# A change to a kernel

A Trainium2 kernel in Tile. Each change is traced through the code before it is run; then its result is given, and at the end why.

## The inputs

From the reference program:

~~~python
kernel_name = 'mk_gps_d1_gnn_r8_2c2545'
~~~

The reference program's inputs, by name, type and shape:

~~~text
x: float32 [6250, 256]
src: int32 [106250]
dst: int32 [106250]
L0_gnn_W0_0: float32 [256, 512]
L0_gnn_b0_0: float32 [512]
L0_gnn_W1_0: float32 [256, 512]
L0_gnn_b1_0: float32 [512]
L0_gnn_W0_1: float32 [512, 256]
L0_gnn_b0_1: float32 [256]
L0_gnn_W1_1: float32 [512, 256]
L0_gnn_b1_1: float32 [256]
L0_mix_Wq: float32 [256, 256]
L0_mix_bq: float32 [256]
L0_mix_Wk: float32 [256, 256]
L0_mix_bk: float32 [256]
L0_mix_Wv: float32 [256, 256]
L0_mix_bv: float32 [256]
L0_mix_Wfc: float32 [256, 256]
L0_mix_bfc: float32 [256]
L0_ffn_Wg: float32 [256, 8]
L0_ffn_bg: float32 [8]
L0_ffn_bias: float32 [8]
L0_ffn_W1: float32 [8, 256, 512]
L0_ffn_b1: float32 [8, 512]
L0_ffn_W2: float32 [8, 512, 256]
L0_ffn_b2: float32 [8, 256]
~~~

## The kernel

This version passes the check below. Parts that the changes do not touch are left out, as marked.

~~~python
from contextlib import ExitStack
import concourse.bass as bass
import concourse.tile as tile
from concourse import mybir
from concourse.masks import make_identity
from concourse._compat import with_exitstack
F32 = mybir.dt.float32
F32R = mybir.dt.float32r
BF16 = mybir.dt.bfloat16
I32 = mybir.dt.int32
AF = mybir.ActivationFunctionType
OP = mybir.AluOpType
AX = mybir.AxisListType
ENG = mybir.EngineType
PSUM = bass.MemoryType.PSUM
DRAM = bass.MemoryType.DRAM
P = 128
T = 4
Q = 19
STEP = 25
BIG = 4096
CAP = 64
EPS = 1e-5
LOWEST = -3.4028234663852886e38
def bcast_rows(ap, n):
    return bass.AP(tensor=ap.tensor, offset=ap.offset, ap=[[0, P], [1, n]])
@with_exitstack
def tile_gps_layer(ctx: ExitStack, tc: tile.TileContext, a, out):
    nc = tc.nc
    x, src, dst = a["x"], a["src"], a["dst"]
    N, D = x.shape
    E = src.shape[0]
    F = a["W0_0"].shape[1]
    NE, _, FE = a["W1e"].shape
    DC, FC, EC = D // P, F // P, FE // P
    H = 8
    DK = D // H
    NB = -(-(N + 1) // P)
    NGRP = -(-NB // T)
    J = NB + 1
    SPAN = NB * P + P
    TILES = (2 * N) // P + NE
    BLANK = NE * SPAN
    NOWHERE, NONE = 2 ** 13, 2 ** 16
    W = D + 1
    GW = (0, W)
    def rows_of(b):
        return min(P, N - b * P)
    def blocks(g):
        return range(g * T, min(NB, g * T + T))
    def load_rows(tiles, bs, queue):
        whole = [b for b in bs if rows_of(b) == P]
        if whole:
            queue.dma_start(
                tiles[:, :len(whole)],
                x[whole[0] * P:(whole[-1] + 1) * P, :].rearrange("(t p) d -> p t d", p=P))
        for i, b in enumerate(bs):
            if (r := rows_of(b)) < P:
                nc.vector.memset(tiles[:, i], 0.0)
                if r > 0:
                    queue.dma_start(tiles[:r, i], x[b * P:b * P + r, :])
    const = ctx.enter_context(tc.tile_pool(name="const", bufs=1))
    dram = ctx.enter_context(tc.tile_pool(name="dram", bufs=1, space=DRAM))
    xnT_d = dram.tile([P, DC, NB * P], F32, name="xnT_d")
    btab = dram.tile([NB * P, D], F32, name="btab")
    rdeg_d = dram.tile([NB * P], F32, name="rdeg_d")
    adjd = dram.tile([NGRP, P, NB, T * P], BF16, name="adjd")
    b1row = dram.tile([NE * FE], F32, name="b1row")
    ybuf = dram.tile([TILES * P, D], F32, name="ybuf")
    tab = dram.tile([NB * P, W], F32, name="tab")
    corr = dram.tile([(NB + 1) * P, W], F32, name="corr")
    ident = const.tile([P, P], F32, name="ident")
    make_identity(nc, ident)
    ones = const.tile([P, P], F32, name="ones")
    nc.vector.memset(ones, 1.0)
    onesb = const.tile([P, P], BF16, name="onesb")
    nc.vector.memset(onesb, 1.0)
    eps = const.tile([P, 1], F32, name="eps")
    nc.vector.memset(eps, EPS)
    jmp = const.tile([P, P], I32, name="jmp")
    nc.gpsimd.iota(jmp, pattern=[[1, P]], base=0, channel_multiplier=-1)
    after = const.tile([P, P], BF16, name="after")
    nc.vector.tensor_scalar(after, jmp, 0.0, None, op0=OP.is_gt)
    before = const.tile([P, P], F32, name="before")
    nc.vector.tensor_scalar(before, jmp, 0.0, None, op0=OP.is_lt)
    spool_ctx = tc.tile_pool(name="sent", bufs=1, side="right")
    spool = spool_ctx.__enter__()
    sent = spool.tile([P, NB, 2, D], F32R, name="sent")
    ppool_ctx = tc.tile_pool(name="place", bufs=1, side="right")
    ppool = ppool_ctx.__enter__()
    iota_i = ppool.tile([P, P], I32, name="iota_i")
    nc.gpsimd.iota(iota_i, pattern=[[1, P]], base=0, channel_multiplier=0)
    iota1 = ppool.tile([P, P], BF16, name="iota1")
    nc.vector.tensor_scalar(iota1, iota_i, 1.0, None, op0=OP.add)
    place = ppool.tile([P, NB, J, 2], BF16, name="place")
    iota2 = ppool.tile([P, P, 2], BF16, name="iota2")
    nc.vector.tensor_copy(iota2, iota1[:, :, None].to_broadcast([P, P, 2]))
    deg = const.tile([P, NB], F32, name="deg")
    rdeg = const.tile([P, NB], F32, name="rdeg")
    misfit = const.tile([1, 1], I32, name="misfit")
    wmix = const.tile([P, DC, D], F32, name="wmix")
    bsumb = const.tile([P, D], F32, name="bsumb")
    with ExitStack() as p1:
        w1 = p1.enter_context(tc.tile_pool(name="wmix", bufs=1))
        pr = p1.enter_context(tc.tile_pool(name="pr", bufs=3, space=PSUM))
        pl_ = p1.enter_context(tc.tile_pool(name="pl", bufs=2, space=PSUM))
        pt1 = p1.enter_context(tc.tile_pool(name="pt1", bufs=2, space=PSUM))
        pgm = p1.enter_context(tc.tile_pool(name="pgm", bufs=1, space=PSUM))
        NP = -(-NB // 2)
        full = max(d for d in range(1, P + 1) if E % d == 0)
        PER = E // full
        CS = PER // STEP
        with ExitStack() as samples:
            sp = samples.enter_context(tc.tile_pool(name="samples", bufs=1))
            dsts = sp.tile([P, PER], I32, name="dsts")
            nc.sync.dma_start(dsts[:full], dst.rearrange("(p k) -> p k", k=PER))
            smf = sp.tile([P, CS], F32, name="smf")
            nc.vector.tensor_copy(smf[:full], dsts[:full].rearrange("p (c s) -> p c s", s=STEP)[:, :, 0])
            edge_i = sp.tile([P, NB], I32, name="edge_i")
            nc.gpsimd.iota(edge_i, pattern=[[P, NB]], base=0, channel_multiplier=0)
            edge = sp.tile([P, NB], F32, name="edge")
            nc.vector.tensor_copy(edge, edge_i)
            less = sp.tile([P, NB, CS], F32, name="less")
            nc.vector.tensor_tensor(less[:full], smf[:full, None, :].to_broadcast([full, NB, CS]),
                                    edge[:full, :, None].to_broadcast([full, NB, CS]), op=OP.is_lt)
            cnt = sp.tile([P, NB], F32, name="cnt")
            nc.vector.tensor_reduce(cnt[:full], less[:full], AX.X, OP.add)
            pb = pt1.tile([P, 512], F32, name="tp")
            nc.tensor.matmul(pb[:1, :NB], ones[:full, :1], cnt[:full], start=True, stop=True)
            begin_f = sp.tile([1, NB], F32, name="begin_f")
            nc.vector.tensor_scalar(begin_f, pb[:1, :NB], -1.0, float(STEP), op0=OP.add, op1=OP.mult)
            begin = w1.tile([1, NB], I32, name="begin")
            nc.vector.tensor_scalar(begin, begin_f, 0.0, float(E - Q * P), op0=OP.max, op1=OP.min)
            row_i = sp.tile([P, NP, Q, 2], I32, name="row_i")
            nc.gpsimd.iota(row_i, pattern=[[2, NP], [0, Q], [1, 2]], base=0, channel_multiplier=0)
            row = w1.tile([P, NP, Q, 2], BF16, name="row")
            nc.vector.tensor_copy(row, row_i)
            bsum = bsumb[:1]
            rowb = sp.tile([1, 3, D], F32, name="rowb")
# ... lines 140 to 142 left out
        wk = p1.enter_context(tc.tile_pool(name="work1", bufs=2))
        sm = p1.enter_context(tc.tile_pool(name="small", bufs=2))
        jdx_i = w1.tile([P, J, 2], I32, name="jdx_i")
        nc.gpsimd.iota(jdx_i, pattern=[[1, J], [0, 2]], base=64, channel_multiplier=0)
        jdx = w1.tile([P, J, 2], BF16, name="jdx")
        nc.vector.tensor_copy(jdx, jdx_i)
        mark = w1.tile([P, P], BF16, name="mark")
        nc.vector.tensor_scalar(mark, jmp, 0.0, float(BIG), op0=OP.is_equal, op1=OP.mult)
        nc.vector.tensor_add(mark, mark, after)
        wkv = w1.tile([P, DC, 2 * D], F32, name="wkv")
        nc.scalar.dma_start(wkv, a["WkvT"].rearrange("(c p) f -> p c f", p=P))
        bkv = w1.tile([1, 2 * D], F32, name="bkv")
        nc.scalar.dma_start(bkv, a["bkv"].rearrange("(o f) -> o f", o=1))
        wq = w1.tile([P, DC, D], F32, name="wq")
        nc.scalar.dma_start(wq, a["Wq"].rearrange("(c p) f -> p c f", p=P))
        wfc = w1.tile([P, DC, D], F32, name="wfc")
        nc.scalar.dma_start(wfc, a["WfcT"].rearrange("(c p) f -> p c f", p=P))
        bq = w1.tile([P, DC], F32, name="bq")
        nc.scalar.dma_start(bq, a["bq"])
        XB = 2
        xns = [w1.tile([P, T, W], F32, name=f"xn{k}") for k in range(XB)]
        for xn in xns:
            nc.vector.memset(xn[:, :, D:], 1.0)
        fits = w1.tile([P, NP, Q, 2], BF16, name="fits")
        gram = pgm.tile([P, 512], F32, name="gram")
# ... lines 168 to 170 left out
        eds = w1.tile([P, NP, 2, 2, Q], I32, name="eds")
        if NB % 2:
            nc.vector.memset(eds[:, NP - 1, :, 1], 0)
        p1.enter_context(tc.manual_schedule(engines={ENG.PE, ENG.DVE, ENG.Activation, ENG.SP}))
        def load_nodes(g):
            load_rows(xns[g % XB][:, :, :D], blocks(g), nc.sync)
        def nodes(g):
# ... lines 178 to 180 left out
            st = wk.tile([P, T, nc.vector.BN_STATS_DIM], F32, name="st")
            mv = wk.tile([P, T, nc.vector.BN_AGGR_DIM], F32, name="mv")
# ... lines 183 to 188 left out
            sd = wk.tile([P, T], F32, name="sd")
            rs = wk.tile([P, T], F32, name="rs")
            off = wk.tile([P, T], F32, name="off")
# ... lines 192 to 205 left out
            xnT = wk.tile([P, DC, T * P], F32, name="xnT", bufs=1)
            for c in range(DC):
                tp = pt1.tile([P, T * P], F32, name="tp")
# ... lines 209 to 226 left out
        def load_edges(n):
            for _, w in zip(range(n), windows):
                at = nc.sync.value_load(begin[0:1, w:w + 1], min_val=0, max_val=E - Q * P)
                for k, e in enumerate((dst, src)):
                    nc.sync.dma_start(eds[:, w // 2, k, w % 2],
                                      e[bass.ds(at, Q * P)].rearrange("(p q) -> p q", q=Q))
        PB, PK = 2, 4
        NBAT = -(-NP // PB)
        facts, hots, ranks = {}, {}, {}
        def pairs(b, size):
            return slice(b * size, min(NP, b * size + size))
        def edges(k):
# ... lines 239 to 241 left out
            tmp = sm.tile([P, PK, 2, 2, Q], I32, name="tmp", bufs=1)
            blk = sm.tile([P, PK, 2, Q, 2], BF16, name="blk", bufs=1)
            loc = sm.tile([P, PK, 2, Q, 2], BF16, name="loc", bufs=1)
# ... lines 245 to 251 left out
            def flat(t):
                return t.rearrange("p a q r -> p a (q r)")
            def tile_(name, dt=BF16, **kw):
                return flat(sm.tile([P, PK, Q, 2], dt, name=name, **kw)[:, :n])
# ... lines 256 to 273 left out
            key = sm.tile([P, PK, Q, 2], BF16, name="key")
# ... lines 275 to 277 left out
            pay = sm.tile([P, PK, 2, Q, 2], BF16, name="pay")
# ... lines 279 to 286 left out
        def of_batch(b):
            k, i = divmod(b, PK // PB)
            n = min(PB, NP - b * PB)
            key, pay, *rest = facts[k]
            s = slice(i * PB, i * PB + n)
            return n, key[:, s], pay[:, s], *(t[:, s] for t in rest)
        QS = [(q, min(Q, q + 4)) for q in range(0, Q, 4)]
        def rank_of(b, m):
            hot, sofar = hots[b]
            i, (q0, q1) = m // len(QS), QS[m % len(QS)]
            pp = pr.tile([P, 4, J * 2], F32, name="rk")
# ... lines 298 to 308 left out
        def count(b):
            n, key, *_ = of_batch(b)
            hot = wk.tile([P, PB, Q, J, 2], BF16, name="hot")
# ... lines 312 to 317 left out
            sofar = wk.tile([P, PB, Q // 2, J * 2], BF16, name="sofar")
# ... lines 319 to 327 left out
        def assign(b):
            n, key, pay, mask, own, base = of_batch(b)
            hot, _ = hots[b]
            rank = sm.tile([P, PB, Q, 2], F32, name="rank")
# ... lines 332 to 337 left out
            def flat(t):
                return t.rearrange("p a q r -> p a (q r)")
            rk = flat(rank[:, :n])
            room = sm.tile([P, PB, Q, 2], F32, name="room")
# ... lines 342 to 349 left out
            slot = sm.tile([P, PB, Q, 2], BF16, name="slot")
            nc.vector.tensor_mul(flat(slot[:, :n]), rk, flat(fit))
            yield
            for i in range(n):
                routes = []
                for q0, q1 in QS:
                    nq = q1 - q0
                    route = wk.tile([P, 4, P, 2], BF16, name="route", bufs=7)
# ... lines 358 to 363 left out
                for q0, q1 in ((0, 8), (8, Q)):
                    carry = wk.tile([P, Q - 8, 2, J, 2], BF16, name="carry", bufs=3)
# ... lines 366 to 372 left out
                pl = pl_.tile([P, 2, 2, J], F32, name="rt")
# ... lines 374 to 391 left out
        def mixing():
# ... lines 393 to 405 left out
            tp = pt1.tile([P, 512], F32, name="tp")
# ... lines 407 to 410 left out
            tp = pt1.tile([P, 512], F32, name="tp")
# ... lines 412 to 416 left out
            for i in range(DC):
                pm = pt1.tile([P, 512], F32, name="tp")
# ... lines 419 to 423 left out
            pm = pt1.tile([P, 512], F32, name="tp")
# ... lines 425 to 436 left out
            for c in range(DC):
                cs = slice(c * P, (c + 1) * P)
                vs = slice(D + c * P, D + (c + 1) * P)
                pm = pt1.tile([P, 512], F32, name="tp")
# ... lines 441 to 443 left out
                nc.tensor.matmul(pm[:, :P], plain[:, vs], bkv[:, cs], start=False, stop=False)
                nc.tensor.matmul(pm[:, :P], bkv[:, vs], biased[:, cs], start=False, stop=True)
                for h in range(P // DK):
                    s = slice(h * DK, (h + 1) * DK)
# ... lines 448 to 450 left out
            for c in range(DC):
                pm = pt1.tile([P, 512], F32, name="tp")
                nc.tensor.matmul(pm[:, :D], vk[:, c, :], wfc[:, c, :], start=True, stop=True)
                nc.scalar.copy(m1[:, c, :], pm[:, :D])
                yield
            yield
            for i in range(DC):
                pm = pt1.tile([P, 512], F32, name="tp")
# ... lines 459 to 463 left out
            pm = pt1.tile([P, 512], F32, name="tp")
# ... lines 465 to 471 left out
            pm = pt1.tile([P, 512], F32, name="tp")
            nc.tensor.matmul(pm[:, :D], ones[:1, :], bsum, start=True, stop=True)
            nc.scalar.copy(bsumb, pm[:, :D])
        def chained(*parts):
            for part in parts:
                yield from part
        EARLY = 2
# ... lines 479 to 488 left out
        load_edges(PK * 2)
        left = chained(*(nodes(g) for g in range(EARLY, NGRP)), mixing())
        per_round = -(-(NGRP - EARLY) * 26 // max(1, NBAT - 2))
        for b in range(NBAT):
            ahead_ = count(b + 1) if b + 1 < NBAT else iter(())
            k = b // (PK // PB) + 1
            more = edges(k) if b % (PK // PB) == 0 and k * PK < NP else iter(())
            next(ahead_, None)
            next(more, None)
# ... lines 498 to 511 left out
        kept = w1.tile([P, 1], F32, name="kept")
        nc.vector.tensor_reduce(kept, fits.rearrange("p a q r -> p (a q r)"), AX.X, OP.add)
        pm = pt1.tile([P, 512], F32, name="tp")
        nc.tensor.matmul(pm[:1, :1], ones[:, :1], kept, start=True, stop=True)
        nc.vector.tensor_scalar(misfit, pm[:1, :1], float(E), None, op0=OP.not_equal)
    wpool_ctx = tc.tile_pool(name="wgnn", bufs=1)
    wpool = wpool_ctx.__enter__()
    weights = {}
    for name in ("W0_0", "W1_0", "W0_1", "W1_1"):
        k, f = a[name].shape
        weights[name] = wpool.tile([P, k // P, f], F32, name="w" + name)
        nc.gpsimd.dma_start(weights[name], a[name].rearrange("(c p) f -> p c f", p=P))
    bh2 = wpool.tile([P, 2, FC], F32, name="bh2")
    nc.gpsimd.dma_start(bh2, a["bh"])
    bh = wpool.tile([P, FC], F32, name="bh")
    nc.gpsimd.tensor_add(bh, bh2[:, 0], bh2[:, 1])
    apool_ctx = tc.tile_pool(name="agg", bufs=1)
    apool = apool_ctx.__enter__()
    aggT = apool.tile([P, DC, NB * P], F32, name="aggT")
    degp = apool.tile([P, NB, NGRP], F32, name="degp")
    def products(pg, sums, adj, g, j):
        n = len(blocks(g))
        if j == 0:
            sums[g] = [pg.tile([P, T * P], F32, name=f"sum{c}") for c in range(DC)]
        for c in range(DC):
            for k in range(2):
                nc.tensor.matmul(sums[g][c][:, :n * P], sent[:, j, k, c * P:(c + 1) * P],
                                 adj[:, :n * P], start=(j == 0 and k == 0),
                                 stop=(j == NB - 1 and k == 1))
    steps = [(g, j) for g in range(NGRP) for j in range(NB)]
    def aggregate():
        with ExitStack() as s:
            hp = s.enter_context(tc.tile_pool(name="hots", bufs=4))
            ap = s.enter_context(tc.tile_pool(name="adj", bufs=4))
            pa = s.enter_context(tc.tile_pool(name="pa", bufs=4, space=PSUM))
            pg = s.enter_context(tc.tile_pool(name="pg", bufs=2, space=PSUM))
            s.enter_context(tc.manual_schedule(engines={ENG.PE, ENG.DVE, ENG.Activation}))
            hots, adjs, sums = {}, {}, {}
            def one_hots(t):
                g, j = steps[t]
                bs = blocks(g)
                n = len(bs)
                def compared(m, v0):
                    oh = hp.tile([P, m, P, 2], BF16, name=f"oh{m}")
                    nc.vector.tensor_tensor(
                        oh, iota2[:, None].to_broadcast([P, m, P, 2]),
                        place[:, j, v0:v0 + m, None, :].to_broadcast([P, m, P, 2]), op=OP.is_equal)
                    return oh
                hots[t] = (compared(n, bs[0]), compared(1, NB) if j in bs else None)
            def adjacency(t):
                g, j = steps[t]
                n = len(blocks(g))
                pt = pa.tile([P, T * P], F32, name="pt")
                oh, rest = hots.pop(t)
                for k, i in enumerate(blocks(g)):
                    cols = pt[:, k * P:(k + 1) * P]
                    if i == j:
                        todo = [(o, r) for o in (oh[:, k], rest[:, 0]) for r in range(2)]
                    else:
                        todo = [(oh[:, k], int(j > i))]
                    for m, (o, r) in enumerate(todo):
                        nc.tensor.matmul(cols, o[:, :, r], o[:, :, 1 - r], start=(m == 0),
                                         stop=(m + 1 == len(todo)))
                adj = ap.tile([P, T * P], F32R, name="adj")
                nc.scalar.activation(adj[:, :n * P], pt[:, :n * P], AF.Copy,
                                     accum_out=degp[:, j, g:g + 1])
                adjs[t] = adj
            def keep(t):
                g, j = steps[t]
                n = len(blocks(g))
                kept = ap.tile([P, T * P], BF16, name="kept")
                nc.vector.tensor_copy(kept[:, :n * P], adjs[t][:, :n * P].bitcast(F32))
                nc.sync.dma_start(adjd[g, :, j, :n * P], kept[:, :n * P])
            AH, AB = 3, 2
            for t in range(len(steps) + AH):
                if t < len(steps):
                    one_hots(t)
                if 0 <= t - AH + AB < len(steps):
                    adjacency(t - AH + AB)
                if t >= AH:
                    g, j = steps[t - AH]
                    keep(t - AH)
                    products(pg, sums, adjs.pop(t - AH), g, j)
                    if j == NB - 1:
                        n = len(blocks(g))
                        cols = slice(g * T * P, (g * T + n) * P)
                        nc.vector.tensor_copy(aggT[:, 0, cols], sums[g][0][:, :n * P])
                        nc.scalar.copy(aggT[:, 1, cols], sums[g][1][:, :n * P])
    def aggregate_any(first_conv):
        CE = E // P
        with tc.If(nc.values_load(misfit[0:1, 0:1], min_val=0, max_val=1) == 1), ExitStack() as s:
            wk = s.enter_context(tc.tile_pool(name="any", bufs=1))
            pp = s.enter_context(tc.tile_pool(name="pany", bufs=1, space=PSUM))
            zero = wk.tile([P, W], F32, name="zero")
            nc.vector.memset(zero, 0.0)
            for b in range(NB + 1):
                nc.sync.dma_start(corr[b * P:(b + 1) * P, :], zero)
            for b in range(NB):
                v = wk.tile([P, W], F32, name="v")
# ... lines 611 to 613 left out
                if r > 0:
                    nc.vector.tensor_add(v[:r, :D], sent[:r, b, 0].bitcast(F32),
                                         sent[:r, b, 1].bitcast(F32))
                nc.sync.dma_start(tab[b * P:(b + 1) * P, :], v)
            spare = wk.tile([P, 1], F32, name="spare")
            sp_i = wk.tile([P, 1], I32, name="sp_i")
            nc.gpsimd.iota(sp_i, pattern=[[0, 1]], base=NB * P, channel_multiplier=1)
            nc.vector.tensor_copy(spare, sp_i)
            def column(load):
                for k in range(2):
                    ix = wk.tile([P, 2], I32, name="ix")
                    load(ix, k)
                    rowsv = wk.tile([P, W], F32, name="rowsv")
                    nc.gpsimd.indirect_dma_start(
                        out=rowsv, out_offset=None, in_=tab,
                        in_offset=bass.IndirectOffsetOnAxis(ap=ix[:, 1:2], axis=0))
                    to = wk.tile([P, 1], F32, name="to")
                    nc.vector.tensor_copy(to, ix[:, 0:1])
                    dg = wk.tile([P, P], F32, name="dg")
                    nc.vector.tensor_scalar(dg, ident, to, None, op0=OP.mult)
                    pt = pp.tile([P, P], F32, name="pt")
                    nc.tensor.matmul(pt, ones, dg, start=True, stop=True)
                    same = wk.tile([P, P], F32, name="same")
                    nc.vector.tensor_scalar(same, pt, to, None, op0=OP.is_equal)
                    pm = pp.tile([P, W], F32, name="pm")
                    nc.tensor.matmul(pm, same, rowsv, start=True, stop=True)
                    earlier = wk.tile([P, P], F32, name="earlier")
                    nc.vector.tensor_mul(earlier, same, before)
                    seen = wk.tile([P, 1], F32, name="seen")
                    nc.vector.tensor_reduce(seen, earlier, AX.X, OP.max)
                    at = wk.tile([P, 1], F32, name="at")
# ... lines 645 to 647 left out
                    at_i = wk.tile([P, 1], I32, name="at_i")
                    nc.vector.tensor_copy(at_i, at)
                    cur = wk.tile([P, W], F32, name="cur")
                    nc.gpsimd.indirect_dma_start(
                        out=cur, out_offset=None, in_=corr,
                        in_offset=bass.IndirectOffsetOnAxis(ap=at_i, axis=0))
                    nc.vector.tensor_add(cur, cur, pm)
                    nc.gpsimd.indirect_dma_start(
                        out=corr, out_offset=bass.IndirectOffsetOnAxis(ap=at_i, axis=0),
                        in_=cur, in_offset=None)
            def full_column(c):
                def load(ix, k):
                    for m, e in enumerate((dst, src) if k == 0 else (src, dst)):
                        nc.sync.dma_start(ix[:, m:m + 1],
                                          e[bass.ds(c * P, P)].rearrange("(p o) -> p o", o=1))
                return load
            with tc.For_i(0, CE, 1) as c:
                column(full_column(c))
            if E % P:
                def load(ix, k):
                    nc.vector.memset(ix, N)
                    for m, e in enumerate((dst, src) if k == 0 else (src, dst)):
                        nc.sync.dma_start(ix[:E % P, m:m + 1],
                                          e[CE * P:].rearrange("(p o) -> p o", o=1))
                column(load)
            for b in range(NB):
                v = wk.tile([P, W], F32, name="v2")
                nc.sync.dma_start(v, corr[b * P:(b + 1) * P, :])
                if first_conv:
                    for c in range(DC):
                        pt = pp.tile([P, P], F32, name="pt")
# ... lines 679 to 681 left out
                else:
                    base = wk.tile([P, D], F32, name="base")
                    nc.sync.dma_start(base, btab[b * P:(b + 1) * P, :])
                    nc.vector.scalar_tensor_tensor(base, v[:, :D], rdeg[:, b:b + 1], base,
                                                   op0=OP.mult, op1=OP.add)
                    nc.sync.dma_start(btab[b * P:(b + 1) * P, :], base)
            if not first_conv:
                nc.vector.memset(rdeg, 0.0)
    aggregate()
    nc.vector.tensor_reduce(deg, degp, AX.X, OP.add)
    aggregate_any(True)
    ppool_ctx.__exit__(None, None, None)
    JL = 7
    lp_ctx = tc.tile_pool(name="reload", bufs=2, side="right")
    lp = lp_ctx.__enter__()
    loaded = {}
    def reload(t):
        g, j = steps[t]
        n = len(blocks(g))
        many = lp.tile([P, JL, T * P], BF16, name="many")
        nc.sync.dma_start(many[:, :, :n * P], adjd[g, :, j:j + JL, :n * P])
        loaded[g, j] = many
    with ExitStack() as p2:
        wk = p2.enter_context(tc.tile_pool(name="work2", bufs=2))
        ph = p2.enter_context(tc.tile_pool(name="ph", bufs=4, space=PSUM))
        py = p2.enter_context(tc.tile_pool(name="py", bufs=2, space=PSUM))
        p2.enter_context(tc.manual_schedule(engines={ENG.PE, ENG.DVE, ENG.Activation, ENG.SP}))
        w = weights
        loads = {}
        def load_group(g):
            bs = blocks(g)
            cols = slice(bs[0] * P, (bs[-1] + 1) * P)
            xnT = wk.tile([P, DC, T * P], F32, name="xnT2")
            nc.sync.dma_start(xnT[:, :, :len(bs) * P], xnT_d[:, :, cols])
            loads[g] = xnT
        load_group(0)
        nc.vector.tensor_scalar(rdeg, deg, 1.0, None, op0=OP.max)
        nc.vector.reciprocal(rdeg, rdeg)
        pd = py.tile([P, 512], F32, name="pz")
        nc.tensor.transpose(pd[:NB, :P], rdeg, ident)
        rdT = wk.tile([P, T * P], F32, name="hT0", bufs=1)[:NB, :P]
        nc.vector.tensor_copy(rdT, pd[:NB, :P])
        nc.sync.dma_start(rdeg_d.rearrange("(b p) -> b p", p=P), rdT)
        for g in range(NGRP):
            bs = blocks(g)
            n = len(bs)
            cols = slice(bs[0] * P, (bs[-1] + 1) * P)
            xnT = loads.pop(g)
            rd = wk.tile([P, T * P], F32, name="rd", bufs=1)
            nc.sync.dma_start(rd[:, :n * P], bcast_rows(rdeg_d[cols], n * P))
            bt = wk.tile([P, T, D], F32, name="bt", bufs=1)
            load_rows(bt, bs, nc.sync)
            if g + 1 < NGRP:
                load_group(g + 1)
            pm = [ph.tile([P, 512], F32, name="mm") for _ in range(FC)]
            for f in range(FC):
                for c in range(DC):
                    nc.tensor.matmul(pm[f][:, :n * P], w["W0_0"][:, c, f * P:(f + 1) * P],
                                     xnT[:, c, :n * P], start=(c == 0), stop=False)
            for c in range(DC):
# ... lines 742 to 744 left out
            hT = [wk.tile([P, T * P], F32, name=f"hT{f}", bufs=1) for f in range(FC)]
            for f in range(FC):
                for c in range(DC):
                    nc.tensor.matmul(pm[f][:, :n * P], w["W1_0"][:, c, f * P:(f + 1) * P],
                                     aggT[:, c, cols], start=False, stop=(c == DC - 1))
                nc.scalar.activation(hT[f][:, :n * P], pm[f][:, :n * P], AF.Relu, bias=bh[:, f:f + 1])
            for i, b in enumerate(bs):
                ts = slice(i * P, (i + 1) * P)
                pb = py.tile([P, 512], F32, name="pb")
# ... lines 754 to 756 left out
                for f in range(FC):
                    nc.tensor.matmul(pb[:, :D], hT[f][:, ts], w["W0_1"][:, f, :], start=False,
                                     stop=(f == FC - 1))
                nc.vector.tensor_add(bt[:, i], bt[:, i], pb[:, :D])
                pz = py.tile([P, 512], F32, name="pz")
                for f in range(FC):
                    nc.tensor.matmul(pz[:, :D], hT[f][:, ts], w["W1_1"][:, f, :], start=(f == 0),
                                     stop=(f == FC - 1))
                nc.scalar.copy(sent[:, b, 0], pz[:, :D])
                nc.vector.tensor_sub(sent[:, b, 1], pz[:, :D], sent[:, b, 0].bitcast(F32))
            nc.sync.dma_start(btab[cols, :].rearrange("(t p) d -> p t d", p=P), bt[:, :n])
            if g == 1:
                for t in range(0, 2 * JL, JL):
# ... lines 770 to 773 left out
    WT, OTHER, SUM, SD, MEAN, R = range(D, D + 6)
    lists = dram.tile([BLANK + P, R], F32, name="lists")
    sync = mybir.DependencyInfo(mybir.DependencyClass.Sync, mybir.DependencyReason.DATA)
    gc = ctx.enter_context(tc.tile_pool(name="gate", bufs=1))
    wg = gc.tile([P, DC, NE], F32, name="wg")
    nc.sync.dma_start(wg, a["Wg"].rearrange("(c p) e -> p c e", p=P))
    bg2 = gc.tile([P, 2, NE], F32, name="bg2")
    nc.sync.dma_start(bg2, bcast_rows(a["bgate"], 2 * NE).rearrange("p (k e) -> p k e", e=NE))
    bg = gc.tile([P, NE], F32, name="bg")
    nc.vector.tensor_add(bg, bg2[:, 0], bg2[:, 1])
    first = gc.tile([P, T, NE], F32, name="first")
    for e in range(NE):
        nc.vector.memset(first[:, :, e], float(NE - e))
    lowest = gc.tile([P, T, NE], F32, name="lowest")
    nc.vector.memset(lowest, LOWEST)
    home_i = gc.tile([P, NE], I32, name="home_i")
    nc.gpsimd.iota(home_i, pattern=[[SPAN, NE]], base=0, channel_multiplier=0)
    home = gc.tile([P, NE], F32, name="home")
    nc.vector.tensor_copy(home, home_i)
    tok_i = gc.tile([P, NB], I32, name="tok_i")
    nc.gpsimd.iota(tok_i, pattern=[[P, NB]], base=0, channel_multiplier=1)
    tok = gc.tile([P, NB], F32, name="tok")
    nc.vector.tensor_copy(tok, tok_i)
    blank = gc.tile([P, R], F32, name="blank")
    nc.vector.memset(blank, 0.0)
    nc.vector.memset(blank[:, OTHER:OTHER + 1], float(NONE))
    nc.vector.memset(blank[:, SUM:SUM + 1], float(NOWHERE))
    nc.sync.dma_start(lists[BLANK:, :], blank)
    ahead = gc.tile([P, NB + 1, NE], BF16, name="ahead")
    nc.vector.memset(ahead[:, 0], 0.0)
    plan = gc.tile([1, 2, P], I32, name="plan")
    ends = gc.tile([1, NE], I32, name="ends")
    shift = gc.tile([P, NE], F32, name="shift")
    we1 = ctx.enter_context(tc.tile_pool(name="wexp1", bufs=1))
    w1e = we1.tile([P, NE, DC, FE], F32, name="w1e")
    b1c = we1.tile([P, NE, FE], F32, name="b1c")
    listed = []
    with ExitStack() as p3:
        wk = p3.enter_context(tc.tile_pool(name="work3", bufs=2))
        ap = p3.enter_context(tc.tile_pool(name="adj2", bufs=5))
        pg = p3.enter_context(tc.tile_pool(name="pg2", bufs=2, space=PSUM))
        ps = p3.enter_context(tc.tile_pool(name="ps3", bufs=2, space=PSUM))
        py = p3.enter_context(tc.tile_pool(name="py3", bufs=2, space=PSUM))
        p3.enter_context(tc.manual_schedule(engines={ENG.PE, ENG.DVE, ENG.Activation}))
        adjs, sums = {}, {}
        def widen(t):
            g, j = steps[t]
            n = len(blocks(g))
            adj = ap.tile([P, T * P], F32R, name="adj2")
            from_ = loaded[g, j - j % JL][:, j % JL, :n * P]
            if t % 2:
                nc.scalar.copy(adj[:, :n * P], from_)
            else:
                nc.vector.tensor_copy(adj[:, :n * P], from_)
            adjs[t] = adj
        def gate(g):
            bs = blocks(g)
            n = len(bs)
            bt = wk.tile([P, T, D], F32, name="bt3")
            nc.sync.dma_start(
                bt[:, :n], btab[bs[0] * P:(bs[-1] + 1) * P, :].rearrange("(t p) d -> p t d", p=P))
            agT = wk.tile([P, DC, T * P], F32, name="agT", bufs=1)
            nc.vector.tensor_copy(agT[:, 0, :n * P], sums[g][0][:, :n * P])
            nc.scalar.copy(agT[:, 1, :n * P], sums[g][1][:, :n * P])
            yield
            yield
            st = wk.tile([P, T, nc.vector.BN_STATS_DIM], F32, name="st3")
            mv = wk.tile([P, T, nc.vector.BN_AGGR_DIM], F32, name="mv3")
            sd = wk.tile([P, T], F32, name="sd3")
            rs = wk.tile([P, T], F32, name="rs3")
            for i, b in enumerate(bs):
                pt = py.tile([P, 512], F32, name="py")
# ... lines 846 to 857 left out
            rows = wk.tile([P, T, 2, R], F32, name="rows", bufs=1)
            for i in range(n):
                nc.vector.tensor_scalar(rows[:, i, 0, :D], bt[:, i], mv[:, i, 0:1], rs[:, i:i + 1],
                                        op0=OP.subtract, op1=OP.mult)
                yield
            nc.gpsimd.tensor_copy(rows[:, :n, 1, :D], rows[:, :n, 0, :D])
            nc.gpsimd.tensor_copy(rows[:, :n, :, SD], sd[:, :n, None].to_broadcast([P, n, 2]))
            nc.gpsimd.tensor_copy(rows[:, :n, :, MEAN], mv[:, :n, 0:1].to_broadcast([P, n, 2]))
            yield
            yT = wk.tile([P, DC, T * P], F32, name="yT", bufs=1)
            for c in range(DC):
                tp = ps.tile([P, T * P], F32, name="tp")
# ... lines 870 to 875 left out
            lg = wk.tile([P, T, NE], F32, name="lg")
            pl = py.tile([P, 512], F32, name="py")
# ... lines 878 to 884 left out
            top = wk.tile([P, 2, T], F32, name="top")
            rank = wk.tile([P, 2, T], F32, name="rank")
            pick = wk.tile([P, 2, T, NE], F32, name="pick")
            l2 = wk.tile([P, T, NE], F32, name="l2")
            nc.vector.tensor_copy(l2[:, :n], lg[:, :n])
            for k in range(2):
# ... lines 891 to 894 left out
                yield
                nc.vector.tensor_mul(pk, pk, first[:, :n])
                nc.vector.tensor_reduce(rank[:, k, :n], pk, AX.X, OP.max)
                yield
                nc.vector.tensor_tensor(pk, first[:, :n],
                                        rank[:, k, :n, None].to_broadcast([P, n, NE]),
                                        op=OP.is_equal)
# ... lines 902 to 904 left out
            gw = wk.tile([P, 2, T], F32, name="gw")
            ex = wk.tile([P, T], F32, name="ex")
            nc.vector.tensor_sub(ex[:, :n], top[:, 1, :n], top[:, 0, :n])
            nc.scalar.activation(ex[:, :n], ex[:, :n], AF.Exp)
            both = wk.tile([P, T, NE], BF16, name="both")
            nc.vector.tensor_add(both[:, :n], pick[:, 0, :n], pick[:, 1, :n])
            yield
            for i, b in enumerate(bs):
                if (r := rows_of(b)) < P:
                    nc.vector.memset(both[:, i], 0.0)
# ... lines 915 to 918 left out
            pr = py.tile([P, 512], F32, name="py")
            nc.tensor.matmul(pr[:, :n * NE], after, both[:, :n].rearrange("p t e -> p (t e)"),
                             start=True, stop=False)
            nc.tensor.matmul(pr[:, :n * NE], onesb,
                             ahead[:, bs[0]:bs[-1] + 1].rearrange("p t e -> p (t e)"),
                             start=False, stop=True)
            nc.vector.tensor_scalar(gw[:, 0, :n], ex[:, :n], 1.0, None, op0=OP.add)
            nc.vector.reciprocal(gw[:, 0, :n], gw[:, 0, :n])
# ... lines 927 to 930 left out
            at = wk.tile([P, T, NE], F32, name="at")
            nc.vector.tensor_tensor(at[:, :n], pr[:, :n * NE].rearrange("p (t e) -> p t e", e=NE),
                                    home[:, None, :].to_broadcast([P, n, NE]), op=OP.add)
            place_f = wk.tile([P, 2, T], F32, name="place_f")
            place_i = wk.tile([P, 2, T], I32, name="place_i")
# ... lines 936 to 941 left out
            late = wk.tile([P, 2, T], F32, name="late")
# ... lines 943 to 946 left out
            for k in range(2):
                nc.vector.scalar_tensor_tensor(rows[:, :n, k, SUM], late[:, k, :n], float(NOWHERE),
                                               tok[:, bs[0]:bs[-1] + 1], op0=OP.mult, op1=OP.add)
                nc.vector.scalar_tensor_tensor(rows[:, :n, k, OTHER], late[:, k, :n], float(NONE),
                                               place_f[:, 1 - k, :n], op0=OP.mult, op1=OP.add)
                yield
            for i, b in enumerate(bs):
                r = rows_of(b)
                if r <= 0:
                    continue
                for k in range(2):
                    st_ = nc.gpsimd.indirect_dma_start(
                        out=lists,
                        out_offset=bass.IndirectOffsetOnAxis(ap=place_i[:r, k, i:i + 1], axis=0),
                        in_=rows[:r, i, k], in_offset=None)
                    tc.declare_no_dep(st_.ins, group="lists", reason="every row has its own place")
                    tc.add_to_no_dep_group("lists", st_.ins)
                    listed.append(st_)
            if g < NE:
                nc.gpsimd.dma_start(w1e[:, g], a["W1e"][g].rearrange("(c p) f -> p c f", p=P))
            elif g == NE:
                nc.gpsimd.dma_start(b1c.rearrange("p e f -> p (e f)"), bcast_rows(b1row, NE * FE))
        AH = 4
        running = iter(())
        for t in range(len(steps) + AH):
            if t < len(steps):
                if steps[t][1] % JL == 0 and steps[t] not in loaded:
                    reload(t)
                widen(t)
            next(running, None)
            if t >= AH:
                g, j = steps[t - AH]
                products(pg, sums, adjs.pop(t - AH), g, j)
                if j == NB - 1:
# ... lines 981 to 985 left out
        pn = py.tile([P, 512], F32, name="py")
        nc.tensor.matmul(pn[:, :NE], onesb, ahead[:, NB], start=True, stop=True)
        nc.vector.tensor_add(ends, pn[:1, :NE], home[:1])
        for e in range(NE):
# ... lines 990 to 994 left out
        til_i = wk.tile([P, NE], I32, name="til_i")
        nc.vector.tensor_scalar(til_i, pn[:, :NE], float(P - 1), None, op0=OP.add)
        nc.vector.tensor_scalar(til_i, til_i, 7, None, op0=OP.logical_shift_right)
        per = wk.tile([P, 2, NE], F32, name="per")
        nc.vector.memset(per[:, 0], 1.0)
        nc.vector.tensor_copy(per[:, 1], til_i)
        upto = wk.tile([P, NE], F32, name="upto")
# ... lines 1002 to 1005 left out
        past = wk.tile([P, NE], F32, name="past")
        nc.vector.tensor_scalar(past, upto, tok[:, 0:1], None, op0=OP.is_le)
        nc.vector.tensor_mul(per, per, past[:, None, :].to_broadcast([P, 2, NE]))
        of = wk.tile([P, 2], F32, name="of")
        nc.vector.tensor_reduce(of, per, AX.X, OP.add)
        spec = wk.tile([P, 2], F32, name="spec")
# ... lines 1012 to 1017 left out
        diag = wk.tile([P, 2, P], F32, name="diag", bufs=1)
        nc.vector.tensor_tensor(diag, ident[:, None, :].to_broadcast([P, 2, P]),
                                spec[:, :, None].to_broadcast([P, 2, P]), op=OP.mult)
        pd = py.tile([P, 512], F32, name="py")
        nc.tensor.matmul(pd[:1, :2 * P], ones[:, :1], diag.rearrange("p k t -> p (k t)"), start=True,
                         stop=True)
        nc.vector.tensor_copy(plan.rearrange("o k t -> o (k t)"), pd[:1, :2 * P])
    lp_ctx.__exit__(None, None, None)
    spool_ctx.__exit__(None, None, None)
    we = ctx.enter_context(tc.tile_pool(name="wexp", bufs=1, side="right"))
    w2e = we.tile([P, NE, EC, D], F32, name="w2e")
    for e in range(NE):
        nc.sync.dma_start(w2e[:, e], a["W2e"][e].rearrange("(c p) d -> p c d", p=P))
    b2c = we.tile([P, NE, D], F32, name="b2c")
    nc.sync.dma_start(b2c.rearrange("p e d -> p (e d)"), bcast_rows(a["b2e"], NE * D))
    with ExitStack() as p4:
        wk = p4.enter_context(tc.tile_pool(name="work4", bufs=4))
        pt4 = p4.enter_context(tc.tile_pool(name="pt4", bufs=2, space=PSUM))
        ph4 = p4.enter_context(tc.tile_pool(name="ph4", bufs=2, space=PSUM))
        po4 = p4.enter_context(tc.tile_pool(name="po4", bufs=2, space=PSUM))
        p4.enter_context(tc.manual_schedule(
            engines={ENG.PE, ENG.DVE, ENG.Activation, ENG.SP, ENG.Pool}))
        tiles, pre, hid, yTs, whose, outs = {}, {}, {}, {}, {}, {}
        gots = [wk.tile([P, D], F32, name=f"got{k}", bufs=1) for k in range(4)]
        for got in gots:
            nc.vector.memset(got, 0.0)
        def load(t):
            at = nc.sync.value_load(plan[0:1, 1, t:t + 1], min_val=0, max_val=BLANK)
            row = wk.tile([P, R], F32, name="row", bufs=9)
            ld = nc.sync.dma_start(row, lists[bass.ds(at, P), :])
            for st in listed:
                tc.add_manual_dep(ld.ins, st.ins.name, sync, reason="lists are complete")
            tiles[t] = row
        def turn(t):
            row = tiles[t]
            tp = pt4.tile([P, DC, P], F32, name="tp4")
            for c in range(DC):
                nc.tensor.transpose(tp[:, c], row[:, c * P:(c + 1) * P], ident)
            yT = wk.tile([P, DC, P], F32, name="yT4")
            nc.scalar.copy(yT, tp)
            yTs[t] = yT
        def up(t):
            yT = yTs.pop(t)
            e, e2 = (q.value_load(plan[0:1, 0, t:t + 1], min_val=0, max_val=NE - 1)
                     for q in (nc.tensor, nc.vector))
            whose[t] = e, e2
            pm = ph4.tile([P, FE], F32, name="pm4")
            for c in range(DC):
                nc.tensor.matmul(pm, yT[:, c], w1e[:, bass.ds(e, 1), c, :].rearrange("p o f -> p (o f)"),
                                 start=(c == 0), stop=(c == DC - 1))
            hb = wk.tile([P, FE], F32, name="hb")
            nc.vector.tensor_add(hb, pm, b1c[:, bass.ds(e2, 1), :].rearrange("p o f -> p (o f)"))
            pre[t] = hb
        def hidden(t):
            hb = pre.pop(t)
            tp = ph4.tile([P, EC, P], F32, name="th4")
            for f in range(EC):
                nc.tensor.transpose(tp[:, f], hb[:, f * P:(f + 1) * P], ident)
            hT = wk.tile([P, EC, P], F32, name="hT4")
            nc.scalar.activation(hT, tp, AF.Relu)
            hid[t] = hT
        def down(t):
            hT, row = hid.pop(t), tiles[t]
            e, e2 = whose.pop(t)
            po = po4.tile([P, D], F32, name="po4")
            for f in range(EC):
                nc.tensor.matmul(po, hT[:, f], w2e[:, bass.ds(e, 1), f, :].rearrange("p o d -> p (o d)"),
                                 start=(f == 0), stop=(f == EC - 1))
            res = wk.tile([P, D], F32, name="res", bufs=5)
            nc.vector.tensor_add(res, po, b2c[:, bass.ds(e2, 1), :].rearrange("p o d -> p (o d)"))
            nc.scalar.mul(res, res, row[:, WT:WT + 1])
            st = nc.sync.dma_start(ybuf[t * P:(t + 1) * P, :], res)
            if t >= 2:
                tc.declare_no_dep(st.ins, group="gathers", reason="they read rows of lists before")
            over = wk.tile([P, NE], F32, name="over")
            nc.vector.tensor_scalar(over, home, row[:, OTHER:OTHER + 1], None, op0=OP.is_le)
            nc.vector.tensor_mul(over, over, shift)
            by = wk.tile([P, 2], F32, name="by")
            nc.vector.tensor_reduce(by[:, 0:1], over, AX.X, OP.add)
            nc.vector.memset(by[:, 1:], 0.0)
            at = wk.tile([P, 2], I32, name="at", bufs=6)
            nc.vector.tensor_add(at, row[:, OTHER:SUM + 1], by)
            outs[t] = res, at
        def gather(t):
            ga = nc.gpsimd.indirect_dma_start(
                out=gots[t % 4], out_offset=None, in_=ybuf,
                in_offset=bass.IndirectOffsetOnAxis(ap=outs[t][1][:, 0:1], axis=0),
                bounds_check=TILES * P - 1, oob_is_err=False)
            tc.add_to_no_dep_group("gathers", ga.ins)
        def total(t):
            res, at = outs.pop(t)
            row = tiles.pop(t)
            both = wk.tile([P, D], F32, name="both")
# ... lines 1111 to 1138 left out
def kernel(**inputs):
# ... lines 1140 to 1143 left out
    def by_partition(b):
        return b.reshape(*b.shape[:-1], -1, P)
# ... lines 1146 to 1162 left out
    a = {k[3:-5]: nc.dram_tensor(k, x.shape, mybir.dt.from_np(x.dtype), kind="ExternalInput").ap()
         for k, x in arrays.items()}
    out = nc.dram_tensor("out_0_dram", v["x"].shape, F32, kind="ExternalOutput").ap()
# ... lines 1166 to 1170 left out
~~~

## The check

Each version is built for the chip and then run in the instruction-level simulator with its race detector on. The run must end, and the outputs must be finite and agree with the reference within bounds. A version can fail by a data race, a semaphore race, a deadlock, NaN or inf, wrong values, a read of memory that it has not written, or a refusal by the build. The simulator fills memory that was never written with NaN and refuses most reads of bytes that still belong to an earlier tile. Tile gives a tile its slot at its first write; tiles of one tag take their slots in the order in which the code first writes them, while other ready work may be reordered; a deadlock over slots is found when the kernel is built. The race detector takes semaphore waits and drains, with what follows from them, as order. Queue order serves between TensorE's matmuls and transposes, except in the row-tile case below; on another engine it does not order a compute instruction's write after an earlier compute instruction's read, whatever the distance. It also counts as data races, when nothing orders them, two engines on one PSUM bank and 32-partition quadrant, reads included; two matmuls from different row tiles of one tiling mode into one bank and quadrant; and two Pool instructions in which different Q7 cores both read or both write the same 16 partitions, the cores being counted from each operand's start partition. A wait on an engine's compute instruction covers its earlier compute instructions. Most reads of SBUF or PSUM bytes last written under another tensor's name are refused, padding included.

## Change 1, to the kernel above

~~~diff
--- before.py
+++ after.py
@@ -517,10 +517,12 @@
     wpool_ctx = tc.tile_pool(name="wgnn", bufs=1)
     wpool = wpool_ctx.__enter__()
     weights = {}
-    for name in ("W0_0", "W1_0", "W0_1", "W1_1"):
-        k, f = a[name].shape
-        weights[name] = wpool.tile([P, k // P, f], F32, name="w" + name)
-        nc.gpsimd.dma_start(weights[name], a[name].rearrange("(c p) f -> p c f", p=P))
+    def load_weights(pool, queue, *names):
+        for name in names:
+            k, f = a[name].shape
+            weights[name] = pool.tile([P, k // P, f], F32, name="w" + name)
+            queue.dma_start(weights[name], a[name].rearrange("(c p) f -> p c f", p=P))
+    load_weights(wpool, nc.gpsimd, "W0_0", "W1_0")
     bh2 = wpool.tile([P, 2, FC], F32, name="bh2")
     nc.gpsimd.dma_start(bh2, a["bh"])
     bh = wpool.tile([P, FC], F32, name="bh")
@@ -529,26 +531,38 @@
     apool = apool_ctx.__enter__()
     aggT = apool.tile([P, DC, NB * P], F32, name="aggT")
     degp = apool.tile([P, NB, NGRP], F32, name="degp")
-    def products(pg, sums, adj, g, j):
+    def products(pg, sums, adj, g, j, first, last):
         n = len(blocks(g))
-        if j == 0:
+        if first:
             sums[g] = [pg.tile([P, T * P], F32, name=f"sum{c}") for c in range(DC)]
         for c in range(DC):
             for k in range(2):
                 nc.tensor.matmul(sums[g][c][:, :n * P], sent[:, j, k, c * P:(c + 1) * P],
-                                 adj[:, :n * P], start=(j == 0 and k == 0),
-                                 stop=(j == NB - 1 and k == 1))
+                                 adj[:, :n * P], start=(first and k == 0),
+                                 stop=(last and k == 1))
     steps = [(g, j) for g in range(NGRP) for j in range(NB)]
     def aggregate():
         with ExitStack() as s:
-            hp = s.enter_context(tc.tile_pool(name="hots", bufs=4))
+            hp = s.enter_context(tc.tile_pool(name="hots", bufs=3))
             ap = s.enter_context(tc.tile_pool(name="adj", bufs=4))
+            tp_ = s.enter_context(tc.tile_pool(name="turned", bufs=3))
             pa = s.enter_context(tc.tile_pool(name="pa", bufs=4, space=PSUM))
             pg = s.enter_context(tc.tile_pool(name="pg", bufs=2, space=PSUM))
-            s.enter_context(tc.manual_schedule(engines={ENG.PE, ENG.DVE, ENG.Activation}))
-            hots, adjs, sums = {}, {}, {}
+            s.enter_context(tc.manual_schedule(engines={ENG.PE, ENG.DVE, ENG.Activation, ENG.SP}))
+            hots, adjs, sums, turned = {}, {}, {}, {}
+            order = [(g, j) for g in range(NGRP) for j in (*range(g * T, NB), *range(g * T))]
+            def is_turned(t):
+                g, j = order[t]
+                return j < g * T
+            def turn_tiles(t):
+                g, j = order[t]
+                bs = blocks(g)
+                tl = tp_.tile([P, T, T, P], BF16, name="turned")
+                for k, i in enumerate(bs):
+                    nc.sync.dma_start(tl[:, :, k, :], adjd[j // T, :, i, :], transpose=True)
+                turned[g, j] = tl
             def one_hots(t):
-                g, j = steps[t]
+                g, j = order[t]
                 bs = blocks(g)
                 n = len(bs)
                 def compared(m, v0):
@@ -559,8 +573,15 @@
                     return oh
                 hots[t] = (compared(n, bs[0]), compared(1, NB) if j in bs else None)
             def adjacency(t):
-                g, j = steps[t]
+                g, j = order[t]
                 n = len(blocks(g))
+                adj = ap.tile([P, T * P], F32R, name="adj")
+                adjs[t] = adj
+                if is_turned(t):
+                    tl = turned[g, j - j % T]
+                    nc.scalar.activation(adj[:, :n * P].rearrange("p (k q) -> p k q", q=P),
+                                         tl[:, j % T, :n], AF.Copy, accum_out=degp[:, j, g:g + 1])
+                    return
                 pt = pa.tile([P, T * P], F32, name="pt")
                 oh, rest = hots.pop(t)
                 for k, i in enumerate(blocks(g)):
@@ -572,27 +593,36 @@
                     for m, (o, r) in enumerate(todo):
                         nc.tensor.matmul(cols, o[:, :, r], o[:, :, 1 - r], start=(m == 0),
                                          stop=(m + 1 == len(todo)))
-                adj = ap.tile([P, T * P], F32R, name="adj")
                 nc.scalar.activation(adj[:, :n * P], pt[:, :n * P], AF.Copy,
                                      accum_out=degp[:, j, g:g + 1])
-                adjs[t] = adj
             def keep(t):
-                g, j = steps[t]
+                g, j = order[t]
                 n = len(blocks(g))
+                if is_turned(t):
+                    if j % T == T - 1:
+                        tl = turned.pop((g, j - j % T))
+                        nc.sync.dma_start(
+                            adjd[g, :, j - T + 1:j + 1, :n * P].rearrange("p j (k q) -> p j k q", q=P),
+                            tl[:, :, :n, :])
+                    return
                 kept = ap.tile([P, T * P], BF16, name="kept")
                 nc.vector.tensor_copy(kept[:, :n * P], adjs[t][:, :n * P].bitcast(F32))
                 nc.sync.dma_start(adjd[g, :, j, :n * P], kept[:, :n * P])
-            AH, AB = 3, 2
-            for t in range(len(steps) + AH):
-                if t < len(steps):
+            AT, AH, AB = 8, 3, 2
+            for t in range(-AT + AH, len(order) + AH):
+                if t + AT - AH < len(order) and is_turned(t + AT - AH) \
+                        and order[t + AT - AH][1] % T == 0:
+                    turn_tiles(t + AT - AH)
+                if 0 <= t < len(order) and not is_turned(t):
                     one_hots(t)
-                if 0 <= t - AH + AB < len(steps):
+                if 0 <= t - AH + AB < len(order):
                     adjacency(t - AH + AB)
                 if t >= AH:
-                    g, j = steps[t - AH]
+                    g, j = order[t - AH]
                     keep(t - AH)
-                    products(pg, sums, adjs.pop(t - AH), g, j)
-                    if j == NB - 1:
+                    edge = [(g * T - 1) % NB, g * T]
+                    products(pg, sums, adjs.pop(t - AH), g, j, j == edge[1], j == edge[0])
+                    if j == edge[0]:
                         n = len(blocks(g))
                         cols = slice(g * T * P, (g * T + n) * P)
                         nc.vector.tensor_copy(aggT[:, 0, cols], sums[g][0][:, :n * P])
@@ -715,6 +745,7 @@
             nc.sync.dma_start(xnT[:, :, :len(bs) * P], xnT_d[:, :, cols])
             loads[g] = xnT
         load_group(0)
+        load_weights(p2.enter_context(tc.tile_pool(name="wgnn2", bufs=1)), nc.scalar, "W0_1", "W1_1")
         nc.vector.tensor_scalar(rdeg, deg, 1.0, None, op0=OP.max)
         nc.vector.reciprocal(rdeg, rdeg)
         pd = py.tile([P, 512], F32, name="pz")
@@ -976,7 +1007,7 @@
             next(running, None)
             if t >= AH:
                 g, j = steps[t - AH]
-                products(pg, sums, adjs.pop(t - AH), g, j)
+                products(pg, sums, adjs.pop(t - AH), g, j, j == 0, j == NB - 1)
                 if j == NB - 1:
                     for _ in running:
                         pass
~~~

### Trace

1. Hunks in order.
 - `load_weights`: of the weights, `wpool` now holds only `W0_0` and `W1_0`, still loaded on the Pool queue.
 - `products` gets `first, last` in place of `j == 0` and `j == NB - 1`; it touches tags `sum0` and `sum1`.
 - `aggregate`: pool "hots" goes from 4 to 3 bufs; a new pool "turned" has 3 bufs of BF16 [P,T,T,P]; SP joins the manual schedule. A new `order` starts each group at `j = g*T`. `turn_tiles` issues DMA transposes from `adjd`.
 - `adjacency`: a turned step copies from `tl` on ScalarE with `accum_out`; the `adj` tile call moves earlier.
 - `keep`: a turned chunk is written to `adjd` by one DMA at `j % T == T-1`.
 - Main loop: `AT, AH, AB = 8, 3, 2`, starting at t = -5, with new `edge` bounds.
 - `p2`: pool "wgnn2" takes `W0_1` and `W1_1` on the ScalarE queue.
 - Phase 3 `products` passes `j == 0, j == NB - 1`.

2. Sizes. `aggT[:, 0]` and `aggT[:, 1]` suggest DC=2, D=256. `reload` takes `j:j+JL` with JL=7, so NB is a multiple of 7. `elif g == NE` loads `b1c`, so NGRP exceeds NE. The working numbers, a smaller example, are NB=21, NGRP=6, with group 5 holding block 20 alone. The kernel itself has N=6250, so NB=49 and NGRP=13, with group 12 holding block 48 alone; the argument below depends only on T=4 and a possibly short last group.

3. Does every group open and close its accumulation once? For g=0, `edge = [20, 0]` and the order is 0..20: start at 0, stop at 20. For g=2 the order is 8..20, 0..7: start at 8, stop at 7. For g=5 it is 20, 0..19: start at 20, stop at 19. `sums[g]` is created at the first of these, and `start=(first and k == 0)` opens the accumulation there. The two c values write different tiles, hence different banks. Each group is evacuated at `j == edge[0]`, its last step. Phase 3 gets the old conditions back.

4. Is a turned tile the right matrix? Step (g,j) has block j on partitions and group g in columns. `adjd[j // T, :, i, :]` is step (j//T, i): block i on partitions q, columns a*128+p for the four blocks of group j//T. Its transpose placed at `tl[:, :, k, :]` gives tl[p,a,k,q] = tile(i → block 4(j//T)+a)[q,p]. `tl[:, j % T, :n]` is then A[i,j] transposed. That equals tile (j,i) only if the adjacency is symmetric. `aggregate_any` scatters `(dst, src) if k == 0 else (src, dst)`, so both directions of every edge are summed into the same result. The diagonal likewise takes both r values. The matrix is symmetric, and counts survive BF16, as `kept` already stored them that way.

5. Was the source written before each transpose? It needs a direct step: i ≥ 4g while j//T < g, so i lies past the start of that earlier group and is_turned is false. For g=1, the first turned step sits at index 21+17=38 and reads (0,4)..(0,7), indices 4..7. Its transpose is issued at t=33, when `keep` has run through index 30 in earlier trips. For g=5, chunk j=16 is index 122 and reads (4,20), index 84+4=88. Issue order alone would not order one DMA's read behind another's write, but `adjd` is a Tile DRAM tile, so a completion wait covers the read after the write. Groups below 5 have all four blocks, so the full 512 columns read were written.

6. Do three "turned" slots suffice? A chunk starting at index u is first written at trip u-5. ScalarE reads its last part, index u+3, at trip u+4; `keep` stores it at trip u+6. When chunk u is written, chunk u-12 was stored at trip u-6. Chunks u-8 and u-4 remain. That makes three live tiles exactly, with the store earlier on SP than the next transpose, so SP does not wait on its own later instruction. In g=5, five chunks (indices 106, 110, 114, 118, 122) follow this spacing.

7. Could SP ordering close a cycle another way? The store of `kept` waits on VectorE, which waits on ScalarE's `adj`, which waits on the PE or on transposes issued 8 indices earlier. Everything points backward in trip order, and `adj` needs indices t-1 to t-3 out of 4 slots.

8. Does "hots" at 3 hold? One `oh4` is written at trip t and consumed at t+1 after the next one is written: two live. `oh1` follows the same pattern for diagonals. At (5,20), `compared(1, ...)` runs twice, making two `oh1` tiles, and earlier ones are long consumed. The following steps are turned and add none.

9. Is the transpose legal? Source BF16, 128 rows; destination SBUF, issued on SP. The Trainium skill asks for HWDGE, 2-byte dtype, a multiple of 16 partitions and 32-byte alignment in its DMA page. Offsets in `tl` are k*256 bytes plus a*1024 bytes; all align. It warns that two transposing streams corrupt each other; only SP transposes here, so one stream exists. The destination is 3-D, [128,4,128], for a [128,512] source. No page says how the builder splits 512 columns over it; column = a*128+p is the natural reading. This stays the weakest point.

10. Turned activation: input BF16 [128,n,128], output F32R viewed the same way, accumulator [128,1]. `widen` already makes BF16-to-F32R copies on ScalarE. Step (j,g) writes `degp[:, j, g]` exactly once, and the sum covers the n*128 values, as the flat form did.

11. Unwritten bytes: in group 5 only `tl[:, :, 0]` is filled. `tl[:, j % T, :n]` and `tl[:, :, :n, :]` read only that with n=1. The `adjd` store covers `:n * P`, and `reload` reads `:n * P`.

12. Space: "turned" adds 3*4096=12288 bytes. "hots" loses 2048+512, and the two weights leave about 4096 each if F=512. The growth is near 1.5 KiB, against a total around 115 KiB at the working numbers and about 206 KiB at the kernel's NB=49. PSUM stays at 4+2*2=8 banks.

13. `wgnn2` opens after work2, ph and py, inside `p2`, and closes before them. `W0_1` and `W1_1` are written by ScalarE-queue DMAs before `hT` products read them through `w = weights`. Tile puts in the waits, including those for reuse of the aggregate pools' bytes. `p2` space is unchanged, as the 8 KiB merely moves.

14. Weighing: no printed line leads to a failure. The riskiest new access is the transposing DMA into `tl[:, :, k, :]`; `adjd[j // T, :, i, :]` is fully stored beforehand, and symmetry makes its contents right. If anything fails, a refusal of that transpose's form is the likeliest. The forecast is a pass.

Verdict before the run: it passes the check (chance of passing: 72 in 100).

### Result

The version passed the check.

## Why change 1 passed

A near version deadlocked:

~~~text
DeadlockException: Deadlock detected!
Tile turned_7674 (needed by I-7675, InstDmaTransposeAnt from kernel.py::562) is waiting for a slot of tag 'turned' (without tag= or offset=, a tile's tag is its name) of pool 'turned' (bufs=3); all of that tag's slots are held by turned_7483, turned_7552, turned_7621.
If the tiles on a line above must be live at the same time, raise bufs= for their tag or give some of them another tag.
  line 1197, in kernel: with tile.TileContext(nc) as tc:
~~~

From that version to this one:

~~~diff
--- before.py
+++ after.py
@@ -609,5 +609,5 @@
                 nc.vector.tensor_copy(kept[:, :n * P], adjs[t][:, :n * P].bitcast(F32))
                 nc.sync.dma_start(adjd[g, :, j, :n * P], kept[:, :n * P])
-            AT, AH, AB = 12, 3, 2
+            AT, AH, AB = 8, 3, 2
             for t in range(-AT + AH, len(order) + AH):
                 if t + AT - AH < len(order) and is_turned(t + AT - AH) \
~~~

The tightest place is tag `turned` with `bufs=3`. With SP under `manual_schedule`, its transposes and stores stay in program order. The chunk whose first index is u is transposed at trip u-AT+AH and stored back when `j % T == T - 1`, at trip u+3+AH = u+6. `AT, AH, AB = 8, 3, 2` puts the transpose at trip u-5. Chunk u-12, the third back when a group has four or more chunks, was stored at trip u-6, one trip before. So only u-8, u-4 and u hold slots: exactly three.

With AT at 12 the transpose moves to trip u-9, while chunk u-12 is still to be stored at u-6. SP then waits for a slot that only its own later store frees. The message shows this: `turned_7674`, needed by `I-7675`, waits while `turned_7483`, `turned_7552` and `turned_7621` hold every slot. It does not name the store; that link comes from the code. The rule, held tiles against `bufs`, comes from the message. The build found it, so no program reached a chip.

The contents hold too: step (j // T, i), of an earlier group, is a direct step and is stored before its transpose, and `aggregate_any` counts both directions of each edge. No run checks the transpose on a chip.

The trace in hindsight. Step 6 decided it: "the store earlier on SP than the next transpose", u-6 against u-5, recounted and right. Two false counts, neither affecting the verdict. Step 5: "through index 30 in earlier trips" should be 29, since at trip 33 `turn_tiles` runs before `keep(30)`. Step 7: "transposes issued 8 indices earlier" should be 6 for ScalarE, trip u-5 against u+1; 8 is the distance to `keep` and `products`. Step 2's working numbers and step 12's "around 115 KiB" are those of the smaller example, not of the kernel. The pass settles step 9's doubt for the build and simulator only: the transposing DMA into `tl[:, :, k, :]` is accepted and gives right values.

To carry over. When a tile is prefetched further ahead on an engine held to program order, and its last reader is issued on that same engine, count the tiles written before that reader frees the oldest one, and compare with `bufs` of the tag.
